# A change to a kernel

A Trainium2 kernel in raw Bass. Each change is traced through the code before it is run; then its result is given, and at the end why.

## The inputs

From the reference program:

~~~python
kernel_name = 'mk_decoder_postln_d2_seqx_r8_83b1b7'
~~~

The reference program's inputs, by name, type and shape:

~~~text
x: float32 [8, 128, 512]
ctx_4096: float32 [8, 128, 512]
L0_attn_Wq: float32 [512, 512]
L0_attn_bq: float32 [512]
L0_attn_Wk: float32 [512, 512]
L0_attn_bk: float32 [512]
L0_attn_Wv: float32 [512, 512]
L0_attn_bv: float32 [512]
L0_attn_Wo: float32 [512, 512]
L0_attn_bo: float32 [512]
L0_ffn_base_W: float32 [512, 512]
L0_ffn_gate_W: float32 [28, 512]
L0_ffn_lora_A: float32 [28, 8, 512]
L0_ffn_lora_B: float32 [28, 512, 8]
L1_attn_Wqkv: float32 [1536, 512]
L1_attn_q_ln_w: float32 [512]
L1_attn_q_ln_b: float32 [512]
L1_attn_k_ln_w: float32 [512]
L1_attn_k_ln_b: float32 [512]
L1_attn_Wout: float32 [512, 512]
L1_xattn_Wq: float32 [1536, 512]
L1_xattn_Wk: float32 [384, 512]
L1_xattn_Wv: float32 [384, 512]
L1_xattn_Wo: float32 [512, 1536]
L1_ffn_A: float32 [8, 16, 512]
L1_ffn_B: float32 [8, 512, 16]
L1_ffn_Wr: float32 [8, 512]
L1_ffn_br: float32 [8]
~~~

## The kernel

This version passes the check below. Parts that the changes do not touch are left out, as marked.

~~~python
from contextlib import ExitStack
import numpy as np
import concourse.bass as bass
from concourse import mybir
F32 = mybir.dt.float32
F32R = mybir.dt.float32r
BF16 = mybir.dt.bfloat16
ALU = mybir.AluOpType
ACT = mybir.ActivationFunctionType
AX = mybir.AxisListType.X
P = 128
B, L, D = 8, 128, 512
KT = D // P
SLOTS = 2
TRIPS = B // SLOTS
LAYERS = 6
# ... lines 17 to 25 left out
XH, XKV, XD = 16, 4, 96
XG = XH // XKV
# ... lines 28 to 32 left out
LH, LR = 8, 16
EPS = 1e-5
# ... lines 35 to 39 left out
def shape_constants():
# ... lines 41 to 56 left out
    hold = lambda m: np.concatenate([m[: L - 1], m[L - 1:].sum(0, keepdims=True)], 0)
# ... lines 58 to 70 left out
    scale, shift = np.zeros((P, 4)), np.zeros((P, 4))
    for which in range(2):
# ... lines 73 to 87 left out
def nth(trip, per_trip, j, before=0):
# ... lines 89 to 96 stand in the diff
        def sb(name, shape, dt=F32):
            at = place[0]
            place[0] += -(-(2 if dt == BF16 else 4) * int(np.prod(shape[1:])) // 32) * 32
            assert place[0] <= ARENA_END, (name, place[0])
            return nc.alloc_sbuf_tensor_at(name, shape, dt, offset=at)
        def sem(name):
            return es.enter_context(nc.semaphore(name))
        def per_slot(name):
            return [sem(f"{name}{s}") for s in range(SLOTS)]
        both = range(SLOTS)
# ... lines 107 to 109 left out
        NL = LH * LR + LH
        WORDS = 32832
        wr = sb("wr", [P, WORDS], F32R)
        def region(at, k, n, parts=P):
# ... lines 114 to 124 left out
        NXG = XG * XD
# ... lines 126 to 136 left out
        w_xq = [region(AT_XQ + g * 2 * KT * NXG, KT, NXG) for g in range(XKV)]
# ... lines 138 to 143 stand in the diff
        table = early("table", [P, 12 * P], SPARE + 32 * P)
        (DX, DC, DCS, DO, DOS, DL, I1, I2, E1, E2, O1, O2) = [table[:, i * P:(i + 1) * P] for i in range(12)]
        br_row = sb("br_row", [P, LH])
        ident = sb("ident", [P, P])
        ident16, causal16 = sb("ident16", [P, P], BF16), sb("causal16", [P, 2, PAD], BF16)
        small = sb("small_sb", [P, 8])
        row_scale, row_shift = small[:, 0:4], small[:, 4:8]
# ... lines 151 to 156 stand in the diff
        st = [sb(f"stats{s}", [P, 176]) for s in both]
        lag2 = [early(f"lag2_{s}", [P, KT, 8], SPARE + 44 * P + 32 * s) for s in both]
        gate2 = [early(f"gate2_{s}", [P, 8], SPARE + 44 * P + 64 + 8 * s) for s in both]
# ... lines 160 to 163 left out
        hTh = sb("hTh", [P, KT, SLOTS, 2, P], F32R)
        hTl = sb("hTl", [P, KT, SLOTS, 2, P], F32R)
        xk_split = sb("xk_split", [XD, SLOTS, 2, XT], F32R)
        bank = [[es.enter_context(nc.psum_tensor(f"bank{s}_{i}", [P, 512], F32)) for i in range(4)] for s in both]
# ... lines 168 to 171 left out
        def xb(trip, s):
            return x_all[:, trip * SLOTS + s, :]
        def view(s, at, n, parts=P):
            return tank[s][0:parts, at:at + n]
# ... lines 176 to 197 left out
        pr = [[view(1 - b % 2, 2048 + 512 * i, 512) for i in range(2)] for b in range(B)]
        pr[1] = sums_of[0][0:2]
# ... lines 200 to 206 stand in the diff
        xpT = [view(s, 2816, XG * XT) for s in both]
# ... lines 208 to 219 stand in the diff
            return xq_banks(trip, g)[0][:, :].rearrange("p (j s t) -> p j s t", j=2, s=SLOTS)
        def third_head(trip, g):
            return xq_banks(trip, g)[1][:, 0:XT].rearrange("p (s t) -> p s t", s=SLOTS)
# ... lines 223 to 231 left out
        w_split = sem("w_split")
        w_hi = sem("w_hi")
        w_hi_rest = sem("w_hi_rest")
# ... lines 235 to 241 stand in the diff
        xT_psum = per_slot("xT_psum")
        xT_hi = per_slot("xT_hi")
        xT_ready = per_slot("xT_ready")
        branch_psum = per_slot("branch_psum")
        ln_var = per_slot("ln_var")
        ln_rstd = per_slot("ln_rstd")
        x_ready = per_slot("x_ready")
# ... lines 249 to 294 left out
        mixture_ready = sem("mixture_ready")
# ... lines 296 to 298 left out
        mixed_ready = per_slot("mixed_ready")
# ... lines 300 to 305 stand in the diff
        xv_psum = per_slot("xv_psum")
# ... lines 307 to 309 left out
        xq_hi = sem("xq_hi")
        xq_ready = sem("xq_ready")
        xk_hi = per_slot("xk_hi")
        xks_ready = per_slot("xks_ready")
        xs_psum = per_slot("xs_psum")
# ... lines 315 to 325 left out
        FREE = len(raw)
# ... lines 327 to 332 left out
        BN, MV, RSTD, SHIFT = slice(0, 6), slice(6, 8), slice(8, 9), slice(9, 10)
        QKBN, QKMV, QKRSTD = slice(12, 24), slice(24, 28), slice(28, 30)
        NEGMAX, ROWMAX, ROWSUM = slice(32, 64), slice(64, 96), slice(96, 128)
        LAGNEG, LAGSUM = slice(128, 132), slice(132, 136)
        TOP2 = slice(136, 144)
        ONE_A, ONE_B, ONE_C = slice(144, 145), slice(145, 146), slice(146, 147)
# ... lines 339 to 352 stand in the diff
            first = c * CH // HT * HT + c % (HT // CH)
# ... lines 354 to 369 left out
        def batch(l, b, per=1, j=1):
            return (l * B + b) * per + j
        def step(l, i, per=1):
# ... lines 373 to 389 left out
        def halved(p):
# ... lines 391 to 396 stand in the diff
            return ap.bitcast(F32)
# ... lines 398 to 411 left out
        def all_tiles(name, at, k, n, parts=P):
# ... lines 413 to 428 left out
                    + [(a["w_al"].rearrange("p k n -> p (k n)"), KT * NL, P, AT_AL, KT * NL)] + all_tiles("w_bl", AT_BL, 1, D))
        PIECES_XQ = [PIECES_XV + KT + j * (KT + NXG // P) for j in range(XKV - 1)]
        PIECES_XO = [PIECES_XQ[g] + KT for g in range(XKV - 1)] + [PIECES_XQ[2] + KT + NXG // P]
        PIECES_FF = PIECES_XO[3] + NXG // P + 2
# ... lines 433 to 439 left out
        def _(sp):
# ... lines 441 to 444 left out
            def fetch(pieces, trip, per_trip, before, which):
                for p, (src, n, parts, _, _) in list(enumerate(pieces))[which]:
                    sp.wait_ge(w_split, nth(trip, per_trip, FREE + p - 1, before))
                    sp.dma_start(raw[p % 2][0:parts, 0:n], src).then_inc(raw_loaded[p % 2], 16)
            def load_context(src, b, s):
                sp.dma_start(cin[s][:, :], row(src, b)).then_inc(c_loaded[s], 16)
# ... lines 451 to 457 stand in the diff
            sp.dma_start(raw_w0(0), a["w0_q"]).then_inc(ld_w0[0], 16)
            for i, n in enumerate(("bq", "bk")):
                sp.dma_start(by_column[i], a[n].partition_broadcast(P)).then_inc(ld_c, 16)
# ... lines 461 to 525 left out
            sp.wait_ge(shift_ready, 2 * B)
            for i, n in enumerate(("qw", "qb", "kw", "kb")):
                sp.dma_start(by_column[i], a[n].partition_broadcast(P)).then_inc(ld_rows, 16)
# ... lines 529 to 541 stand in the diff
        def _(pe):
            mm = nc.tensor.matmul
            def mm3(dst, lhs, rhs, start, stop):
                mm(dst, lhs[1], rhs[0], start=start, stop=False)
                mm(dst, lhs[0], rhs[1], start=False, stop=False)
                return mm(dst, lhs[0], rhs[0], start=False, stop=stop)
            def pair(w, *at):
                return w[0][at], w[1][at]
# ... lines 550 to 563 stand in the diff
                    return
# ... lines 565 to 762 left out
            def mixture_period(k):
# ... lines 764 to 772 left out
# ... lines 773 to 779 stand in the diff
                    shifted_sum(k - 1)
            def gates_and_rank(trip, s):
                pe.wait_ge(xT_ready[s], turned(trip, MOE))
# ... lines 783 to 814 left out
            def cross_kept_values(trip, s, n):
                t = 1 - n
                if n > 0:
# ... lines 818 to 824 stand in the diff
# ... lines 825 to 829 left out
            def cross_q(trip, g, tiles_of_q=range(XG - 1)):
                for j in tiles_of_q:
                    if j == 0:
# ... lines 833 to 838 stand in the diff
                        out_rows = xq_banks(trip, g)[j // 2][:, j % 2 * XT:(j % 2 + 1) * XT]
                        ins = mm3(out_rows, pair(w_xq[g], ALL, k, slice(j * P, (j + 1) * P)),
                                  (hTh[:, k, :, 1, :], hTl[:, k, :, 1, :]), k == 0, k == KT - 1)
                    if j > 0:
                        ins.then_inc(xq_psum, 1)
# ... lines 844 to 873 left out
            def cross_out(trip, s, g):
                pe.wait_ge(xo_ready[s], nth(trip, XKV, g + 1))
                pe.wait_ge(w_split, FREE + PIECES_XO[g] + XG * XD // P)
                n = XG * XD // P
                for m in range(n):
                    ins = mm3(bank[s][3][:, :], (hTh[:, m, s, 0, :], hTl[:, m, s, 0, :]), pair(w_xo, ALL, g * n + m),
                              g == 0 and m == 0, g == XKV - 1 and m == n - 1)
                if g == XKV - 1:
# ... lines 882 to 905 stand in the diff
# ... lines 906 to 937 left out
            pe.wait_ge(w_split, FREE + PIECES_MOE)
            each(gates_and_rank, 0)
            each(base, 0)
# ... lines 941 to 953 stand in the diff
            each(gates_and_rank, 2)
            for i in range(FIRST + 1, FIRST + 3):
# ... lines 956 to 962 stand in the diff
# ... lines 963 to 969 left out
# ... lines 970 to 976 stand in the diff
            ins.then_inc(xT_psum[1], 1)
# ... lines 978 to 989 left out
            pe.wait_ge(w_split, FREE + PIECES_XV + KT)
            for s in (1, 0):
                cross_kept_values(0, s, 0)
# ... lines 993 to 1038 stand in the diff
                copy(x_place(l, b)[0], tiles(m_bank[u % 2][:, :])).then_inc(x_rows_hi, 1)
# ... lines 1040 to 1043 left out
            def qk_split(l, i, b):
# ... lines 1045 to 1050 left out
                for e in range(2):
                    ins = av(qk[b % RING][:, 2 * i + e, :, :], tiles(m_bank[u % 2][:, :]), ACT.Identity,
                             bias=row_shift[:, 2 * i + e:2 * i + e + 1], scale=row_scale[:, 2 * i + e:2 * i + e + 1])
# ... lines 1054 to 1156 left out
            def gated_split(trip, s):
                act.wait_ge(mixedT_psum[s], mix(trip, MOE))
                copy(hTh[0:GH * ER, 0:2, s, 0, :], tiles(bank[s][2][0:GH * ER, 0:2 * P], 2)).then_inc(inner_hi[s], 1)
# ... lines 1160 to 1165 stand in the diff
                elif trip == 0:
                    act.wait_ge(v_ready, batch(1, B - 1))
                copy(hTh[:, :, s, 0, :], tiles(cin[s][:, :])).then_inc(inner_hi[s], 1)
# ... lines 1169 to 1177 left out
            def cross_kept_values(trip, s, n):
# ... lines 1179 to 1183 left out
                copy(xv[s][:, t * NKV:(t + 1) * NKV], bank_of_xv(trip, s, n)[:, 0:NKV]).then_inc(xv_ready[s], 1)
            def cross_q(trip, g):
                n = nth(trip, 2 * XKV, 2 * g)
# ... lines 1187 to 1192 stand in the diff
                act.wait_ge(xq_psum, n + 2)
                copy(fourth[2 * NARROW:XD], third_head(trip, g)[XD:P]).then_inc(xq_fourth, 1)
                copy(hi[:, 2, :, :], third_head(trip, g)[0:XD])
                act.wait_ge(xq_fourth, nth(trip, XKV, g + 1))
                copy(hi[:, 3, :, :], fourth).then_inc(xq_hi, 1)
# ... lines 1198 to 1202 left out
            def cross_probs(trip, s, g):
                if (trip, s, g) == (0, 1, 0):
                    act.wait_ge(xs_psum[s], 2)
                for i in range(2):
                    act.wait_ge(xmax_ready[s], nth(trip, 2 * XKV, 2 * g + i + 1))
                    for j in range(2):
                        h = 2 * i + j
                        ins = av(xp[s][:, h * XT:(h + 1) * XT], bank[s][i][:, j * XT:(j + 1) * XT], ACT.Exp,
                                 bias=st[s][:, NEGMAX.start + h:NEGMAX.start + h + 1], scale=XD ** -0.5,
# ... lines 1212 to 1217 left out
            def route_exp(trip, s):
                act.wait_ge(mixmax_ready[s], mix(trip, FF))
                av(st[s][:, EIGHT], st[s][:, EIGHT], ACT.Exp, bias=st[s][:, ONE_A], scale=1.0,
# ... lines 1221 to 1236 stand in the diff
            for i in range(FIRST, DRAIN + 1):
# ... lines 1238 to 1260 left out
                context_spectrum(3, i)
# ... lines 1262 to 1300 stand in the diff
            attention_step(1, DRAIN + 2)
# ... lines 1302 to 1308 left out
            o_split(1, B - 1)
# ... lines 1310 to 1338 stand in the diff
            for i in range(FREE):
                nc.gpsimd.memset(raw[i][:, 0:1], 0.0).then_inc(w_split, 1)
# ... lines 1341 to 1343 left out
            def steps_done(ins):
                pool_taken[0] += 1
                ins.then_inc(pool_step, 1)
                pool.wait_ge(pool_step, pool_taken[0])
            def hold():
                pool.nop(nofuse=True)
# ... lines 1350 to 1401 left out
            def rstd(y, trip, s):
                pool.wait_ge(ln_var[s], seq(trip, y))
                nc.gpsimd.tensor_tensor(st[s][:, RSTD], st[s][:, MV][:, 1:2], half[:, 0:1], ALU.pow
                                        ).then_inc(ln_rstd[s], 1)
                if y in NORMED_BY_ACT:
                    pool.wait_ge(ln_rstd[s], normed(trip, y, 1))
# ... lines 1408 to 1417 stand in the diff
                nc.gpsimd.tensor_tensor(lo, src, f32(hi), ALU.subtract).then_inc(w_split, 1)
            def split(pieces, p, trip, per_trip, before, alone):
# ... lines 1420 to 1425 left out
            def each(step, *args):
                for s in both:
                    step(*args, s) if step is rstd else step(args[0], s, *args[1:])
# ... lines 1429 to 1558 left out
            for p in range(2 * KT, 2 * KT + XG * XD // P):
                split(rest, p, 0, 0, PIECES_XV, PIECES_ALONE)
# ... lines 1561 to 1575 stand in the diff
# ... lines 1576 to 1578 left out
            def steps_done(y, trip, ins):
                taken[0] += 1
                ins.then_inc(dve_step, 1)
# ... lines 1582 to 1589 stand in the diff
# ... lines 1590 to 1674 left out
            def attention_step(l, i):
# ... lines 1676 to 1695 left out
                for n, kind in enumerate("qk"):
                    if of_step(i, kind) is not None:
# ... lines 1698 to 1706 stand in the diff
                var = st[s][:, MV][:, 1:2]
                v.tensor_scalar(var, var, EPS, None, ALU.add).then_inc(ln_var[s], 1)
# ... lines 1709 to 1744 left out
            def add_mixture(b):
# ... lines 1746 to 1753 left out
                var = st[s][:, LAGMV][:, 1:2]
# ... lines 1755 to 1770 left out
            def gated(trip, s):
# ... lines 1772 to 1775 left out
                steps_done(MOE, trip, v.reciprocal(st[s][:, ONE_C], st[s][:, ONE_B]))
                steps_done(MOE, trip, v.tensor_scalar(e, e, st[s][:, ONE_C], 16.0 / ER, ALU.mult, ALU.mult))
# ... lines 1778 to 1789 stand in the diff
                hi, lo = xq_of(trip, g)
                dve.wait_ge(xq_hi, nth(trip, XKV, g + 1))
                v.tensor_tensor(lo[:, 0:2, :, :], two_heads(trip, g)[0:XD], f32(hi[:, 0:2, :, :]), ALU.subtract)
                v.tensor_tensor(lo[:, 2, :, :], third_head(trip, g)[0:XD], f32(hi[:, 2, :, :]), ALU.subtract)
                v.tensor_tensor(lo[:, 3, :, :], fourth, f32(hi[:, 3, :, :]), ALU.subtract).then_inc(xq_ready, 1)
            def cross_split(trip, s, g):
                dve.wait_ge(xk_hi[s], nth(trip, XKV, g + 1))
                v.tensor_tensor(xks[s][1], xkT[s][:, g * XT:(g + 1) * XT], f32(xks[s][0]), ALU.subtract).then_inc(xks_ready[s], 1)
# ... lines 1798 to 1817 left out
            def cross_heads(trip, s, g):
                dve.wait_ge(xo_hi[s], nth(trip, XKV, g + 1))
                n = XG * XD // P
                v.tensor_tensor(hTl[:, 0:n, s, 0, :], tiles(bank[s][0][:, 0:XG * XD], n), f32(hTh[:, 0:n, s, 0, :]), ALU.subtract
                                ).then_inc(xo_ready[s], 1)
# ... lines 1823 to 1829 stand in the diff
                dve.wait_ge(mixexp_ready[s], mix(trip, FF))
# ... lines 1831 to 1868 stand in the diff
# ... lines 1869 to 1882 left out
# ... lines 1883 to 1919 stand in the diff
            weighed(1, B - 2)
# ... lines 1921 to 1929 left out
# ... lines 1930 to 1955 stand in the diff
def kernel(**inputs):
# ... lines 1957 to 1960 left out
    turned = i["ctx_4096"].transpose(0, 2, 1).reshape(B, KT, P, L).transpose(0, 2, 1, 3).reshape(B, P, D)
# ... lines 1962 to 1992 left out
~~~

## The check

Each version is built for the chip and then run in the instruction-level simulator with its race detector on. The run must end, and the outputs must be finite and agree with the reference within bounds. A version can fail by a data race, a semaphore race, a deadlock, NaN or inf, wrong values, a read of memory that it has not written, or a refusal by the build. The simulator fills memory that was never written with NaN and refuses most reads of bytes that still belong to an earlier tile.

## Change 1, to the kernel above

~~~diff
--- before.py
+++ after.py
@@ -89,8 +89,7 @@
     return trip * per_trip + (j + before)
 def decoder(nc, a, out):
     A0, AC, MOE, A1, XA, FF = range(LAYERS)
-    NORMED_BY_ACT = (MOE, FF)
-    TURNED = {MOE: 0, XA: 1, FF: 2}
+    NORMED_BY_ACT = (MOE,)
     es = ExitStack()
     with es:
         place = [ARENA]
@@ -138,6 +137,7 @@
         w_xk = region(AT_XK, KT, NKV)
         w_xv, w_xo = region(AT_XV, KT, NKV), region(AT_XO, NXO, D)
         w_al, w_bl = region(AT_AL, KT, NL), region(AT_BL, 1, D)
+        at_raw = place[0]
         raw = [sb(f"raw{i}", [P, max(PIECE, KT * NL)]) for i in range(2)]
         def early(name, shape, at):
             return nc.alloc_sbuf_tensor_at(name, shape, F32, offset=ARENA + 4 * at)
@@ -151,6 +151,7 @@
         half = sb("half", [P, 2])
         scratch = sb("scratch", [P, H])
         x_all = sb("x_all", [P, B, D])
+        at_cin = place[0]
         cin = [sb(f"cin{s}", [P, D]) for s in both]
         at_tank = place[0]
         tank = [sb(f"tank{s}", [P, TANK]) for s in both]
@@ -200,7 +201,7 @@
         lagv = [view(1 - s, 3072, 512) for s in both]
         lage = [view(1 - s, 3584, 512) for s in both]
         hg = [view(0, 256 * s, NE * ER) for s in both]
-        low = [view(s, 0, P) for s in both]
+        low = [view(0, 3840 + s * P, P) for s in both]
         xkT = [view(s, 0, XKV * XT, XD) for s in both]
         xv = [view(s, 1024, 2 * NKV) for s in both]
         xp = [view(s, 1792, XG * XT) for s in both]
@@ -208,12 +209,14 @@
         xq_parts = [wr[0:XD, at:at + XG * XT].rearrange("p (j s t) -> p j s t", j=XG, s=SLOTS) for at in (AT_AL, AT_BL)]
         first_xq = [nc.alloc_sbuf_tensor_at(f"first_xq{i}", [XD, XG, SLOTS, P], F32R, offset=at_tank + 4 * (TANK + 1792 + i * XG * XT))
                     [:, :, :, :] for i in range(2)]
+        later_xq = [nc.alloc_sbuf_tensor_at(f"later_xq{i}", [XD, XG, SLOTS, P], F32R, offset=at)[:, :, :, :]
+                    for i, at in enumerate((at_raw, at_cin))]
         fourth = view(1, 3840, XT, XD).rearrange("p (s t) -> p s t", s=SLOTS)
         xks = [(xk_split[:, s, 0, :], xk_split[:, s, 1, :]) for s in both]
         places = ([(j * WIDE // P, j * WIDE % P, j, 0, WIDE) for j in range(4)]
                   + [(4 * WIDE // P, j * NARROW, j, WIDE, NARROW) for j in range(4)])
         def xq_of(trip, g):
-            return first_xq if (trip, g) == (0, 0) else xq_parts
+            return later_xq if trip > 0 else first_xq if g == 0 else xq_parts
         def xq_banks(trip, g):
             return bank[0][2], bank[0][0] if (trip, g) == (0, 0) else bank[1][2]
         def two_heads(trip, g):
@@ -235,7 +238,6 @@
         dve_step = sem("dve_step")
         x_loaded = per_slot("x_loaded")
         x_rest = sem("x_rest")
-        ld_small = sem("ld_small")
         c_loaded = per_slot("c_loaded")
         stored = per_slot("stored")
         x_biased = sem("x_biased")
@@ -300,6 +302,13 @@
         mixedT_psum = per_slot("mixedT_psum")
         mixedT_ready = per_slot("mixedT_ready")
         inner_hi = per_slot("inner_hi")
+        low_hi = sem("low_hi")
+        cross_added = sem("cross_added")
+        ff_psum = sem("ff_psum")
+        ff_added = sem("ff_added")
+        ff_var = sem("ff_var")
+        ff_rstd = sem("ff_rstd")
+        ff_ready = sem("ff_ready")
         cT_ready = per_slot("cT_ready")
         xk_psum = sem("xk_psum")
         xk_ready = sem("xk_ready")
@@ -339,14 +348,20 @@
         EIGHT = slice(148, 156)
         LAGBN, LAGMV, LAGRSTD, LAGSHIFT = slice(160, 166), slice(166, 168), slice(168, 169), slice(169, 170)
         def seq(trip, y, j=1):
-            return nth(trip, 1, j, {A0: 0, MOE: 1, A1: 2, XA: 3, FF: 4}[y] * TRIPS)
+            return nth(trip, 1, j, {A0: 0, MOE: 1, A1: 2, XA: 3}[y] * TRIPS)
         def branched(trip, y, j=1):
-            return nth(trip, 1, j, {MOE: 0, XA: 1, FF: 2}[y] * TRIPS)
-        def turned(trip, y, ahead=0):
-            return nth(trip, 1, 1 + ahead, TURNED[y] * TRIPS)
+            return nth(trip, 1, j, {MOE: 0, XA: 1}[y] * TRIPS)
+        def turned(trip, y):
+            if y == MOE:
+                return trip + 1
+            if y == XA:
+                return TRIPS + max(1, 2 * trip)
+            return TRIPS + 2 * trip + (3 if trip + 1 < TRIPS else 2)
+        def inner(trip, y):
+            return nth(trip, 1, 1, {MOE: 0, XA: 1}[y] * TRIPS)
         def normed(trip, y, j):
-            per_trip = [0 if z in (A0, AC, A1) else 2 if z in NORMED_BY_ACT else 1 for z in range(LAYERS)]
-            return nth(trip, per_trip[y], j, TRIPS * sum(per_trip[:y]))
+            per_trip = {MOE: 2, XA: 1}[y]
+            return nth(trip, per_trip, j, {MOE: 0, XA: 2}[y] * TRIPS)
         def one_of(trip):
             return nth(trip, 1, 1)
         def heads_of(c):
@@ -391,6 +406,8 @@
             return len([q for q in HALVED if q < p])
         def shared(i):
             return i // STEPS, i % STEPS % 2, i % STEPS // 2
+        def row_of(trip, s, per=1, j=1):
+            return nth(trip * SLOTS + s, per, j)
         def mix(trip, y):
             return nth(trip, 1, 1, TRIPS if y == FF else 0)
         def f32(ap):
@@ -451,7 +468,7 @@
             def context_used(trip, s):
                 sp.wait_ge(cT_ready[s], one_of(trip))
             def store(trip, s):
-                sp.wait_ge(x_ready[s], seq(trip, FF))
+                sp.wait_ge(ff_ready, row_of(trip, s))
                 sp.dma_start(row(out, trip * SLOTS + s), xb(trip, s)).then_inc(stored[s], 16)
             load_x(0)
             sp.dma_start(ident[:, :], a["masks"][:, 0:P]).then_inc(ld_masks, 16)
@@ -529,13 +546,19 @@
             fetch(pieces, 0, 0, PIECES_A0, slice(B + 4, None))
             self_attention(1)
             fetch(pieces_from_A1(), 0, 0, PIECES_XV, slice(2, None))
-            for t in range(TRIPS - 1):
-                for s in both:
-                    context_used(t, s)
-                    load_context(a["ctxT"], (t + 1) * SLOTS + s, s)
             for t in range(TRIPS):
                 for s in both:
-                    store(t, s)
+                    if t + 1 < TRIPS:
+                        context_used(t, s)
+                        if t > 0:
+                            for e in both:
+                                sp.wait_ge(xs_psum[e], nth(t, 2 * XKV, 2 * XKV))
+                        load_context(a["ctxT"], (t + 1) * SLOTS + s, s)
+                for s in both:
+                    if t > 0:
+                        store(t - 1, s)
+            for s in both:
+                store(TRIPS - 1, s)
             for s in both:
                 sp.wait_ge(stored[s], 16 * TRIPS)
         @block.tensor
@@ -550,14 +573,13 @@
             ALL = slice(None)
             def xT(s, k):
                 return hTh[:, k, s, 1, :], hTl[:, k, s, 1, :]
-            def x_to_features(trip, s, y, ahead, b):
-                t, of = (0, y + 1) if trip + ahead == TRIPS else (trip + ahead, y)
-                if of - 1 == AC:
-                    pe.wait_ge(mixture_ready, t * SLOTS + s + 1)
+            def x_to_features(trip, s, y, b):
+                if y == MOE:
+                    pe.wait_ge(mixture_ready, trip * SLOTS + s + 1)
                 else:
-                    pe.wait_ge(x_ready[s], seq(t, of - 1))
+                    pe.wait_ge(x_ready[s], seq(trip, {XA: A1, FF: XA}[y]))
                 for m in range(KT):
-                    ins = nc.tensor.transpose(bank[s][b][:, m * P:(m + 1) * P], xb(t, s)[:, m * P:(m + 1) * P], ident[:, :])
+                    ins = nc.tensor.transpose(bank[s][b][:, m * P:(m + 1) * P], xb(trip, s)[:, m * P:(m + 1) * P], ident[:, :])
                 ins.then_inc(xT_psum[s], 1)
             def bank_taken(u):
                 if u < 2:
@@ -773,7 +795,7 @@
                 if k == B - 1:
                     pe.wait_ge(ctxf_ready, 2 * B)
                     pe.wait_ge(lagf_ready, 2 * (B - 1))
-                    each(x_to_features, 0, MOE, 0, 2)
+                    each(x_to_features, 0, MOE, 2)
                 if 2 <= k < B - 1:
                     shifted_sum(k - 2)
                 if k >= B - 2:
@@ -818,7 +840,7 @@
                     pe.wait_ge(xv_ready[s], nth(trip, 2, 1))
                     pe.wait_ge(cT_ready[s], one_of(trip))
                 elif trip > 0:
-                    pe.wait_ge(ln_var[s], seq(trip, XA, 0))
+                    pe.wait_ge(cross_added, row_of(trip - 1, s))
                 if trip == 0 and n == 0:
                     pe.wait_ge(exp_ready, step(1, B * STEPS - 1, 2))
                 if trip == 0 and n > 0 and s > 0:
@@ -833,6 +855,8 @@
                         for s in both:
                             pe.wait_ge(xT_ready[s], turned(trip, XA))
                         pe.wait_ge(xq_ready, nth(trip, XKV, g))
+                        if trip > 1 and g == 0:
+                            pe.wait_ge(ff_added, row_of(trip - 2, 1))
                         if g > 0:
                             pe.wait_ge(w_split, FREE + PIECES_XQ[g - 1] + KT)
                     for k in range(KT):
@@ -882,24 +906,21 @@
                     ins.then_inc(branch_psum[s], 1)
             def routes_and_low(trip, s):
                 pe.wait_ge(xT_ready[s], turned(trip, FF))
+                if trip == 0:
+                    pe.wait_ge(w_split, FREE + PIECES_FF)
                 for k in range(KT):
-                    ins = mm3(bank[s][0][:, 0:NL], xT(s, k), pair(w_al, ALL, k), k == 0, k == KT - 1)
+                    ins = mm3(bank[s][2][:, 0:NL], xT(s, k), pair(w_al, ALL, k), k == 0, k == KT - 1)
                 ins.then_inc(mix_psum[s], 1)
             def low_to_rank(trip, s):
                 pe.wait_ge(mixed_ready[s], mix(trip, FF))
                 nc.tensor.transpose(bank[s][2][:, 0:P], low[s], ident[:, :]).then_inc(mixedT_psum[s], 1)
             def heads_out(trip, s):
                 pe.wait_ge(mixedT_ready[s], mix(trip, FF))
-                mm3(bank[s][3][:, :], (hTh[:, 0, s, 0, :], hTl[:, 0, s, 0, :]), pair(w_bl, ALL, 0), True, True).then_inc(branch_psum[s], 1)
+                mm3(bank[s][2][:, :], (hTh[:, KT - 1, s, 0, :], hTl[:, KT - 1, s, 0, :]), pair(w_bl, ALL, 0), True, True
+                    ).then_inc(ff_psum, 1)
             def each(step, trip, *args):
                 for s in both:
                     step(trip, s, *args)
-            def last_layer(trip, more):
-                each(routes_and_low, trip)
-                if more:
-                    each(x_to_features, trip, FF, 1, 1)
-                each(low_to_rank, trip)
-                each(heads_out, trip)
             pe.wait_ge(ld_masks, 16)
             for i in range(FIRST, DRAIN):
                 attention_step(0, i)
@@ -941,13 +962,13 @@
             lag_weights_to_lags(B - 1)
             lag_spectrum(B - 1)
             each(gated_to_rank, 0)
-            each(x_to_features, 0, MOE, 1, 0)
+            each(x_to_features, 1, MOE, 0)
             each(experts_out, 0)
             each(gates_and_rank, 1)
             each(base, 1)
             shifted_sum(B - 1)
             each(gated_to_rank, 1)
-            each(x_to_features, 1, MOE, 1, 0)
+            each(x_to_features, 2, MOE, 0)
             each(experts_out, 1)
             pe.wait_ge(w_split, FREE + PIECES_QKV1)
             attention_step(1, FIRST)
@@ -956,7 +977,7 @@
                 attention_step(1, i)
             each(base, 2)
             each(gated_to_rank, 2)
-            each(x_to_features, 2, MOE, 1, 0)
+            each(x_to_features, 3, MOE, 0)
             each(experts_out, 2)
             for i in range(FIRST + 3, FIRST + 5):
                 attention_step(1, i)
@@ -970,7 +991,7 @@
             maxima_turned(1, B - 1)
             scores(1, DRAIN)
             pe.wait_ge(max_ready, step(1, B * STEPS - 1, 2))
-            x_to_features(0, 0, XA, 0, 2)
+            x_to_features(0, 0, XA, 2)
             pe.wait_ge(x_ready[1], seq(0, A1))
             for m in range(KT):
                 ins = nc.tensor.transpose(bank[0][0][:, m * P:(m + 1) * P], xb(0, 1)[:, m * P:(m + 1) * P], ident[:, :])
@@ -993,46 +1014,56 @@
             cross_kept_values(0, 1, 1)
             attention_out(1, B - 1)
             for trip in range(TRIPS):
-                if trip > 0:
+                more, behind = trip + 1 < TRIPS, trip > 0
+                if behind:
                     cross_q(trip, 0)
                     each(cross_kept_values, trip, 0)
                 cross_keys(trip)
-                if trip > 0:
+                if behind:
                     cross_kept_values(trip, 1, 1)
                 cross_kept_values(trip, 0, 1)
                 for g in range(XKV):
                     each(cross_scores, trip, g)
                     if g + 1 < XKV:
                         cross_q(trip, g + 1)
-                    else:
-                        each(x_to_features, trip, XA, 1, 2)
+                    elif behind:
+                        each(routes_and_low, trip - 1)
                     if g > 0:
                         each(cross_out, trip, g - 1)
+                    if g + 2 == XKV and behind:
+                        pe.wait_ge(xq_ready, nth(trip, XKV, XKV))
+                        each(x_to_features, trip - 1, FF, 2)
                     each(cross_probsT, trip, g)
                     each(cross_values, trip, g)
-                each(cross_out, trip, XKV - 1)
-            pe.wait_ge(w_split, FREE + PIECES_FF)
-            for trip in range(TRIPS - 1):
-                last_layer(trip, True)
-            last_layer(TRIPS - 1, False)
+                if behind:
+                    each(low_to_rank, trip - 1)
+                if more:
+                    each(x_to_features, trip + 1, XA, 1)
+                cross_out(trip, 0, XKV - 1)
+                if behind:
+                    each(heads_out, trip - 1)
+                cross_out(trip, 1, XKV - 1)
+            each(x_to_features, TRIPS - 1, FF, 1)
+            pe.wait_ge(ff_added, row_of(TRIPS - 2, 1))
+            each(routes_and_low, TRIPS - 1)
+            each(low_to_rank, TRIPS - 1)
+            each(heads_out, TRIPS - 1)
         @block.scalar
         def _(act):
             av = nc.scalar.activation
             copy = nc.scalar.copy
-            def xT_split(trip, s, y, ahead, b):
-                act.wait_ge(xT_psum[s], turned(trip, y, ahead))
+            def xT_split(trip, s, y, b):
+                act.wait_ge(xT_psum[s], turned(trip, y))
                 copy(hTh[:, :, s, 1, :], tiles(bank[s][b][:, :])).then_inc(xT_hi[s], 1)
-            def norm_x(y, trip, s):
-                act.wait_ge(ln_rstd[s], normed(trip, y, 2))
+            def norm_x(trip, s):
+                act.wait_ge(ln_rstd[s], normed(trip, MOE, 2))
                 av(xb(trip, s), xb(trip, s), ACT.Identity, bias=st[s][:, SHIFT], scale=st[s][:, RSTD]).then_inc(x_ready[s], 1)
             def split_hi(pieces, p, trip, per_trip, done):
                 src, hi, _ = halves(pieces, p)
                 act.wait_ge(raw_loaded[p % 2], loaded_piece(p, trip, per_trip, done))
                 copy(hi, src).then_inc(w_hi, 1)
-            def close_layer(y, trip):
-                for s in both:
-                    if y in NORMED_BY_ACT:
-                        norm_x(y, trip, s)
+            def close_layer(trip):
+                each(norm_x, trip)
             def x_rows_split(l, b):
                 u = m_uses[l, "x", b]
                 act.wait_ge(m_full[u % 2], u // 2 + 1)
@@ -1160,6 +1191,8 @@
             def context_split(trip, s):
                 act.wait_ge(c_loaded[s], nth(trip, 16, 16, 16 * TRIPS))
                 act.wait_ge(branch_psum[s], branched(trip, XA, 0))
+                if trip > 1:
+                    act.wait_ge(ff_psum, row_of(trip - 2, s))
                 if trip == 0 and s == 0:
                     u = m_uses[1, "o", B - 1]
                     act.wait_ge(m_full[u % 2], u // 2 + 1)
@@ -1187,6 +1220,8 @@
                 hi = xq_of(trip, g)[0]
                 act.wait_ge(xq_psum, n + 1)
                 act.wait_ge(xq_ready, nth(trip, XKV, g))
+                if (trip, g) == (1, 0):
+                    act.wait_ge(w_split, FREE + PIECES_FF)
                 copy(hi[:, 0:2, :, :], two_heads(trip, g)[0:XD])
                 for j in range(2):
                     copy(fourth[j * NARROW:(j + 1) * NARROW], two_heads(trip, g)[XD:P, j])
@@ -1221,16 +1256,13 @@
                    accum_out=st[s][:, ONE_B]).then_inc(mixexp_ready[s], 1)
             def low_split(trip, s):
                 act.wait_ge(mixedT_psum[s], mix(trip, FF))
-                copy(hTh[:, 0, s, 0, :], bank[s][2][:, 0:P]).then_inc(inner_hi[s], 1)
+                copy(hTh[:, KT - 1, s, 0, :], bank[s][2][:, 0:P]).then_inc(low_hi, 1)
+            def ff_norm(trip, s):
+                act.wait_ge(ff_rstd, row_of(trip, s, 2, 2))
+                av(xb(trip, s), xb(trip, s), ACT.Identity, bias=st[s][:, LAGSHIFT], scale=st[s][:, LAGRSTD]).then_inc(ff_ready, 1)
             def each(step, trip, *args):
                 for s in both:
                     step(trip, s, *args)
-            def last_layer(trip, more):
-                each(route_exp, trip)
-                if more:
-                    each(xT_split, trip, FF, 1, 1)
-                each(low_split, trip)
-                close_layer(FF, trip)
             x_rows_split(0, 0)
             for i in range(2):
                 first_weights(i)
@@ -1262,39 +1294,39 @@
             piece_hi(4)
             for k in range(2, B):
                 mixture_period(k)
-            each(xT_split, 0, MOE, 0, 2)
+            each(xT_split, 0, MOE, 2)
             lag_weights(B - 1)
             norm_mixture(B - 4)
             each(gate_exp, 0)
             lag_weightsT(B - 1)
             lag_spectrum(B - 1)
             each(gated_split, 0)
-            each(xT_split, 0, MOE, 1, 0)
+            each(xT_split, 1, MOE, 0)
             norm_mixture(B - 3)
-            close_layer(MOE, 0)
+            close_layer(0)
             each(gate_exp, 1)
             each(gated_split, 1)
-            each(xT_split, 1, MOE, 1, 0)
+            each(xT_split, 2, MOE, 0)
             norm_mixture(B - 2)
             norm_mixture(B - 1)
             attention_step(1, FIRST)
-            close_layer(MOE, 1)
+            close_layer(1)
             each(gate_exp, 2)
             for i in range(FIRST + 1, FIRST + 3):
                 attention_step(1, i)
             each(gated_split, 2)
-            each(xT_split, 2, MOE, 1, 0)
+            each(xT_split, 3, MOE, 0)
             for i in range(FIRST + 3, FIRST + 5):
                 attention_step(1, i)
-            close_layer(MOE, 2)
+            close_layer(2)
             each(gate_exp, 3)
             for i in range(FIRST + 5, FIRST + 7):
                 attention_step(1, i)
             each(gated_split, 3)
-            close_layer(MOE, 3)
+            close_layer(3)
             for i in range(START + 1, DRAIN + 1):
                 attention_step(1, i)
-            xT_split(0, 0, XA, 0, 2)
+            xT_split(0, 0, XA, 2)
             act.wait_ge(xT_psum[1], turned(0, XA))
             copy(hTh[:, :, 1, 1, :], tiles(bank[0][0][:, :])).then_inc(xT_hi[1], 1)
             attention_step(1, DRAIN + 1)
@@ -1310,29 +1342,39 @@
             cross_kept_values(0, 1, 1)
             context_split(0, 0)
             for trip in range(TRIPS):
-                if trip > 0:
+                more, behind = trip + 1 < TRIPS, trip > 0
+                if behind:
                     each(context_split, trip)
                     cross_q(trip, 0)
                     each(cross_kept_values, trip, 0)
                 cross_keys(trip)
                 each(cross_split, trip, 0)
-                if trip > 0:
+                if behind:
                     cross_kept_values(trip, 1, 1)
                 cross_kept_values(trip, 0, 1)
+                if trip > 1:
+                    each(ff_norm, trip - 2)
                 for g in range(XKV):
                     each(cross_probs, trip, g)
                     if g + 1 < XKV:
                         cross_q(trip, g + 1)
-                    else:
-                        each(xT_split, trip, XA, 1, 2)
+                    elif behind:
+                        each(route_exp, trip - 1)
                     for s in both:
                         if g + 1 < XKV:
                             cross_split(trip, s, g + 1)
+                        if g + 2 == XKV and behind and s == 0:
+                            each(xT_split, trip - 1, FF, 2)
                         cross_heads(trip, s, g)
-                close_layer(XA, trip)
-            for trip in range(TRIPS - 1):
-                last_layer(trip, True)
-            last_layer(TRIPS - 1, False)
+                if behind:
+                    each(low_split, trip - 1)
+                if more:
+                    each(xT_split, trip + 1, XA, 1)
+            each(xT_split, TRIPS - 1, FF, 1)
+            each(ff_norm, TRIPS - 2)
+            each(route_exp, TRIPS - 1)
+            each(low_split, TRIPS - 1)
+            each(ff_norm, TRIPS - 1)
         @block.gpsimd
         def _(pool):
             nc.gpsimd.memset(half[:, :], -0.5).then_inc(consts_ready, 1)
@@ -1408,10 +1450,13 @@
                     hold()
                     nc.gpsimd.tensor_scalar(st[s][:, SHIFT], st[s][:, MV][:, 0:1], st[s][:, RSTD], -1.0, ALU.mult, ALU.mult
                                             ).then_inc(ln_rstd[s], 1)
-            def rstd_qk(trip, s):
-                pool.wait_ge(qk_var[s], one_of(trip))
-                nc.gpsimd.tensor_tensor(st[s][:, QKRSTD], st[s][:, QKMV].rearrange("p (a b) -> p a b", b=2)[:, :, 1],
-                                        half[:, 0:2], ALU.pow).then_inc(qk_rstd[s], 1)
+            def ff_rows(trip, s):
+                pool.wait_ge(ff_var, row_of(trip, s))
+                nc.gpsimd.tensor_tensor(st[s][:, LAGRSTD], st[s][:, LAGMV][:, 1:2], half[:, 0:1], ALU.pow).then_inc(ff_rstd, 1)
+                pool.wait_ge(ff_rstd, row_of(trip, s, 2, 1))
+                hold()
+                nc.gpsimd.tensor_scalar(st[s][:, LAGSHIFT], st[s][:, LAGMV][:, 0:1], st[s][:, LAGRSTD], -1.0, ALU.mult, ALU.mult
+                                        ).then_inc(ff_rstd, 1)
             def split_lo(pieces, p, trip, per_trip, done):
                 src, hi, lo = halves(pieces, p)
                 pool.wait_ge(w_hi, nth(trip, per_trip, p + 1, done))
@@ -1561,15 +1606,16 @@
             norm_rows(A1, B - 1)
             for p in range(2 * KT + XG * XD // P, len(rest) - 2):
                 split(rest, p, 0, 0, PIECES_XV, PIECES_ALONE)
-            for trip in range(TRIPS - 1):
-                each(rstd, XA, trip)
             for s in both:
-                pool.wait_ge(xs_psum[s], 2 * XKV * TRIPS)
+                pool.wait_ge(xs_psum[s], 2 * XKV)
             for p in range(len(rest) - 2, len(rest)):
                 split(rest, p, 0, 0, PIECES_XV, PIECES_ALONE)
-            each(rstd, XA, TRIPS - 1)
             for trip in range(TRIPS):
-                each(rstd, FF, trip)
+                if 0 < trip < TRIPS - 1:
+                    each(ff_rows, trip - 1)
+                each(rstd, XA, trip)
+            each(ff_rows, TRIPS - 2)
+            each(ff_rows, TRIPS - 1)
         @block.vector
         def _(dve):
             v = nc.vector
@@ -1582,8 +1628,8 @@
                 dve.wait_ge(dve_step, taken[0])
             def hold():
                 dve.nop(nofuse=True)
-            def xT_split(trip, s, y, ahead, b):
-                dve.wait_ge(xT_hi[s], turned(trip, y, ahead))
+            def xT_split(trip, s, y, b):
+                dve.wait_ge(xT_hi[s], turned(trip, y))
                 v.tensor_tensor(hTl[:, :, s, 1, :], tiles(bank[s][b][:, :]), f32(hTh[:, :, s, 1, :]), ALU.subtract
                                 ).then_inc(xT_ready[s], 1)
             def x_rows_rest(l, b):
@@ -1698,9 +1744,17 @@
                         (biased, clipped)[l](n, b + 2)
                         if l == 1 and i < 0:
                             token_moments(n, b + 2)
-            def residual(y, trip, s, at):
-                dve.wait_ge(branch_psum[s], branched(trip, y))
-                steps_done(y, trip, v.tensor_tensor(xb(trip, s), bank[s][at][:, :], xb(trip, s), ALU.add))
+            def residual(trip, s):
+                dve.wait_ge(branch_psum[s], branched(trip, MOE))
+                steps_done(MOE, trip, v.tensor_tensor(xb(trip, s), bank[s][3][:, :], xb(trip, s), ALU.add))
+                moments(MOE, trip, s)
+            def cross_add(trip, s):
+                dve.wait_ge(branch_psum[s], branched(trip, XA))
+                v.tensor_tensor(xb(trip, s), bank[s][3][:, :], xb(trip, s), ALU.add).then_inc(cross_added, 1)
+            def cross_moments(trip, s):
+                dve.wait_ge(cross_added, row_of(trip, s))
+                moments(XA, trip, s)
+            def moments(y, trip, s):
                 steps_done(y, trip, v.bn_stats(st[s][:, BN], xb(trip, s)))
                 hold()
                 steps_done(y, trip, v.bn_aggr(st[s][:, MV], st[s][:, BN]))
@@ -1778,12 +1832,12 @@
                 v.tensor_tensor(hg[s].rearrange("p (e r) -> p e r", e=NE), bank[s][0][:, NE:NG].rearrange("p (e r) -> p e r", e=NE),
                                 e.unsqueeze(2).broadcast_to([P, NE, ER]), ALU.mult).then_inc(mixed_ready[s], 1)
             def gated_split(trip, s):
-                dve.wait_ge(inner_hi[s], turned(trip, MOE))
+                dve.wait_ge(inner_hi[s], inner(trip, MOE))
                 n = GH * ER
                 v.tensor_tensor(hTl[0:n, 0:2, s, 0, :], tiles(bank[s][2][0:n, 0:2 * P], 2), f32(hTh[0:n, 0:2, s, 0, :]),
                                 ALU.subtract).then_inc(mixedT_ready[s], 1)
             def context_split(trip, s):
-                dve.wait_ge(inner_hi[s], turned(trip, XA))
+                dve.wait_ge(inner_hi[s], inner(trip, XA))
                 v.tensor_tensor(hTl[:, :, s, 0, :], tiles(cin[s][:, :]), f32(hTh[:, :, s, 0, :]), ALU.subtract
                                 ).then_inc(cT_ready[s], 1)
             def cross_q(trip, g):
@@ -1823,7 +1877,7 @@
             def routes(trip, s):
                 dve.wait_ge(mix_psum[s], mix(trip, FF))
                 e = st[s][:, EIGHT]
-                steps_done(FF, trip, v.tensor_tensor(e, bank[s][0][:, LH * LR:NL], br_row[:, :], ALU.add))
+                steps_done(FF, trip, v.tensor_tensor(e, bank[s][2][:, LH * LR:NL], br_row[:, :], ALU.add))
                 steps_done(FF, trip, v.tensor_reduce(st[s][:, ONE_C], e, AX, ALU.max))
                 v.tensor_scalar(st[s][:, ONE_A], st[s][:, ONE_C], -1.0, None, ALU.mult).then_inc(mixmax_ready[s], 1)
             def routed(trip, s):
@@ -1831,38 +1885,36 @@
                 e = st[s][:, EIGHT]
                 steps_done(FF, trip, v.reciprocal(st[s][:, ONE_C], st[s][:, ONE_B]))
                 steps_done(FF, trip, v.tensor_scalar(e, e, st[s][:, ONE_C], LH * 32.0 / LR, ALU.mult, ALU.mult))
-                v.tensor_tensor(low[s].rearrange("p (h r) -> p h r", h=LH), bank[s][0][:, 0:LH * LR].rearrange("p (h r) -> p h r", h=LH),
+                v.tensor_tensor(low[s].rearrange("p (h r) -> p h r", h=LH), bank[s][2][:, 0:LH * LR].rearrange("p (h r) -> p h r", h=LH),
                                 e.unsqueeze(2).broadcast_to([P, LH, LR]), ALU.mult).then_inc(mixed_ready[s], 1)
             def low_split(trip, s):
-                dve.wait_ge(inner_hi[s], turned(trip, FF))
-                v.tensor_tensor(hTl[:, 0, s, 0, :], bank[s][2][:, 0:P], f32(hTh[:, 0, s, 0, :]), ALU.subtract
+                dve.wait_ge(low_hi, row_of(trip, s))
+                v.tensor_tensor(hTl[:, KT - 1, s, 0, :], bank[s][2][:, 0:P], f32(hTh[:, KT - 1, s, 0, :]), ALU.subtract
                                 ).then_inc(mixedT_ready[s], 1)
+            def ff_add(trip, s):
+                dve.wait_ge(ff_psum, row_of(trip, s))
+                v.tensor_tensor(xb(trip, s), bank[s][2][:, :], xb(trip, s), ALU.add).then_inc(ff_added, 1)
+            def ff_moments(trip, s):
+                dve.wait_ge(ff_added, row_of(trip, s))
+                steps_done(FF, trip, v.bn_stats(st[s][:, LAGBN], xb(trip, s)))
+                steps_done(FF, trip, v.bn_aggr(st[s][:, LAGMV], st[s][:, LAGBN]))
+                var = st[s][:, LAGMV][:, 1:2]
+                v.tensor_scalar(var, var, EPS, None, ALU.add).then_inc(ff_var, 1)
             def each(step, trip, *args):
                 for s in both:
                     step(trip, s, *args)
-            def norm_x(y, trip, s):
-                dve.wait_ge(ln_rstd[s], normed(trip, y, 1))
+            def norm_x_of_cross(trip, s):
+                dve.wait_ge(ln_rstd[s], normed(trip, XA, 1))
                 v.tensor_scalar(xb(trip, s), xb(trip, s), st[s][:, MV][:, 0:1], st[s][:, RSTD], ALU.subtract, ALU.mult
                                 ).then_inc(x_ready[s], 1)
-            def close_layer(y, trip, at):
-                for s in both:
-                    residual(y, trip, s, at)
-                for s in both:
-                    if y not in NORMED_BY_ACT:
-                        norm_x(y, trip, s)
+            def close_layer(trip):
+                each(residual, trip)
             x_rows_rest(0, 0)
             for i in range(2):
                 first_weights(i)
             dve.wait_ge(ld_masks, 16)
             dve.wait_ge(ld_c, 16 * EARLY)
             tables()
-            def last_layer(trip, more):
-                each(routes, trip)
-                each(routed, trip)
-                if more:
-                    each(xT_split, trip, FF, 1, 1)
-                each(low_split, trip)
-                close_layer(FF, trip, 3)
             for i in range(FIRST, DRAIN + 1):
                 attention_step(0, i)
             sums_turned(0, B - 2)
@@ -1883,37 +1935,37 @@
             for k in range(2, B):
                 mixture_period(k)
             add_mixture(B - 3)
-            each(xT_split, 0, MOE, 0, 2)
+            each(xT_split, 0, MOE, 2)
             each(top_gates, 0)
             add_mixture(B - 2)
             each(gated, 0)
             each(gated_split, 0)
-            each(xT_split, 0, MOE, 1, 0)
-            close_layer(MOE, 0, 3)
+            each(xT_split, 1, MOE, 0)
+            close_layer(0)
             each(top_gates, 1)
             each(gated, 1)
             add_mixture(B - 1)
             each(gated_split, 1)
-            each(xT_split, 1, MOE, 1, 0)
+            each(xT_split, 2, MOE, 0)
             attention_step(1, FIRST)
-            close_layer(MOE, 1, 3)
+            close_layer(1)
             each(top_gates, 2)
             for i in range(FIRST + 1, FIRST + 3):
                 attention_step(1, i)
             each(gated, 2)
             each(gated_split, 2)
-            each(xT_split, 2, MOE, 1, 0)
-            close_layer(MOE, 2, 3)
+            each(xT_split, 3, MOE, 0)
+            close_layer(2)
             for i in range(FIRST + 3, FIRST + 5):
                 attention_step(1, i)
             each(top_gates, 3)
             each(gated, 3)
             attention_step(1, FIRST + 5)
             each(gated_split, 3)
-            close_layer(MOE, 3, 3)
+            close_layer(3)
             for i in range(START, DRAIN + 1):
                 attention_step(1, i)
-            xT_split(0, 0, XA, 0, 2)
+            xT_split(0, 0, XA, 2)
             dve.wait_ge(xT_hi[1], turned(0, XA))
             v.tensor_tensor(hTl[:, :, 1, 1, :], tiles(bank[0][0][:, :]), f32(hTh[:, :, 1, 1, :]), ALU.subtract).then_inc(xT_ready[1], 1)
             sums_turned(1, B - 2)
@@ -1930,26 +1982,50 @@
             context_split(0, 0)
             row_moments(1, B - 1)
             for trip in range(TRIPS):
-                if trip > 0:
+                more, behind = trip + 1 < TRIPS, trip > 0
+                if behind:
                     each(context_split, trip)
+                    each(norm_x_of_cross, trip - 1)
                     cross_q(trip, 0)
                 each(cross_split, trip, 0)
                 for g in range(XKV):
                     each(cross_max, trip, g)
+                    if g + 1 == XKV and behind:
+                        each(routes, trip - 1)
                     each(cross_norm, trip, g)
+                    if g + 1 < XKV:
+                        cross_q(trip, g + 1)
                     each(cross_probsT, trip, g)
-                    if g + 1 == XKV:
-                        each(xT_split, trip, XA, 1, 2)
-                    else:
-                        cross_q(trip, g + 1)
+                    if g + 1 == XKV and behind:
+                        each(routed, trip - 1)
                     for s in both:
                         if g + 1 < XKV:
                             cross_split(trip, s, g + 1)
+                        if g + 2 == XKV and behind:
+                            xT_split(trip - 1, s, FF, 2)
                         cross_heads(trip, s, g)
-                close_layer(XA, trip, 3)
-            for trip in range(TRIPS - 1):
-                last_layer(trip, True)
-            last_layer(TRIPS - 1, False)
+                if behind:
+                    each(low_split, trip - 1)
+                if more:
+                    each(xT_split, trip + 1, XA, 1)
+                    if behind:
+                        each(ff_add, trip - 1)
+                    each(cross_add, trip)
+                    if behind:
+                        each(ff_moments, trip - 1)
+                    each(cross_moments, trip)
+            for s in both:
+                cross_add(TRIPS - 1, s)
+                cross_moments(TRIPS - 1, s)
+            each(norm_x_of_cross, TRIPS - 1)
+            each(ff_add, TRIPS - 2)
+            each(xT_split, TRIPS - 1, FF, 1)
+            each(ff_moments, TRIPS - 2)
+            each(routes, TRIPS - 1)
+            each(routed, TRIPS - 1)
+            each(low_split, TRIPS - 1)
+            each(ff_add, TRIPS - 1)
+            each(ff_moments, TRIPS - 1)
 def features_first(w):
     n, k = w.shape
     return np.ascontiguousarray(w.T.reshape(k // P, P, n).transpose(1, 0, 2))
~~~

### Trace

1. Hunks in order.
- `NORMED_BY_ACT` loses FF; `TURNED` goes.
- `at_raw`, `at_cin`; `later_xq` overlays raw and cin. `low` moves to tank[0] at 3840. `xq_of` picks by trip.
- `ld_small` goes; `low_hi`, `cross_added`, `ff_psum`, `ff_added`, `ff_var`, `ff_rstd`, `ff_ready` come.
- `seq`, `branched`, `turned`, `inner`, `normed`, `row_of` recount.
- SP: context loads wait on `xs_psum`; stores wait on `ff_ready`.
- PE: FF of trip-1 runs inside cross trip, in bank[s][2]; XA transposes use bank[s][1]; low uses tile KT-1 of hTh/hTl.
- ACT: matching splits, `ff_norm`, new waits in `context_split` and `cross_q`.
- Pool: `ff_rows`, `rstd_qk` removed, last two pieces split earlier.
- DVE: `cross_add`, moments, norm, `ff_add`, `ff_moments`; `cross_q` before `cross_probsT`.

2. `xT_psum[s]` counts. MOE gives 1 to 4. XA 0 gives 5, and `turned(0, XA)` = 4+max(1,0) = 5. In trip 0 XA 1 gives 6 = 4+2. Trip 1: FF 0 gives 7 = 4+0+3, XA 2 gives 8 = 4+4. Trip 2: FF 1 is 9, XA 3 is 10. Trip 3: FF 2 is 11 = 4+4+3. Tail: FF 3 is 12 = 4+6+2. ACT and DVE split in this order, so `xT_hi` and `xT_ready` agree.

3. Other counts. `seq(trip, XA)` = 12+trip+1 follows three groups of four. `branched(1, XA, 0)` = 5: four MOE plus one XA. `inner(trip, XA)` = 4+trip+1, and low now uses `low_hi`. `normed(trip, XA, 1)` = 8+trip+1, because MOE gives 2 per trip. `row_of(t, s, 2, 2)` = 2(2t+s)+2 matches Pool's two increments per row, s=0 then s=1. Each new semaphore has one producing engine, in row order, so no foreign increment can satisfy a wait.

4. Is `later_xq` large enough and alone? One part is 4·2·128·4 = 4096 bytes. LH=8, LR=16 give NL=136, so each raw is at least 4·136·4 = 2176 bytes, 4352 for both. cin is 2·2048 = 4096 bytes exactly. Both fit, on 96 partitions. No arena space is added.

5. Does hi at raw overwrite a piece still in use? ACT waits `w_split >= FREE + PIECES_FF` at (1, 0) before its first write. `PIECES_FF` includes the two final pieces, and the lo subtraction from raw carries the increment. Can that wait hang? Pool waits `xs_psum[s] >= 8`, which trip 0's four score groups reach, then splits the two. SP's fetch of piece p needs only pieces up to p-2, so both loads can be issued before that. No cycle. The same wait protects AT_AL and AT_BL: `xq_parts` is now read only in trip 0, last by scores, done at 8.

6. Does lo at cin collide with context data? DVE writes lo for trip 1 after `each(context_split, trip)`, which waits `inner_hi`, so ACT's read and the DMA before it are over. The next load, for t=1, waits both `xs_psum[e] >= 16`, so all PE readers are done. For t=0 no lo lies in cin. Repeated g inside a trip: ACT passes both `cross_probs(trip, s, g)`, whose `xmax_ready` follows scores(g), before writing g+1; DVE passes `cross_max`. Closed.

7. Bank[s][2] through trip 1. `cross_q(1, 3)` uses banks [0][2] and [1][2]; PE waits `xq_ready >= 8`, then transposes x(0). DVE reaches `cross_q(trip, 3)` before `cross_probsT(2)`, so PE blocked ahead of its probsT does not deadlock DVE; ACT issues its `cross_q` right after `cross_probs(2)`. `routes_and_low` waits `xT_ready` 7, after both split reads. `low_to_rank` waits `mixed_ready`, after DVE's last read of the low columns. `heads_out` waits `mixedT_ready`, after both low splits. Trip 2's `cross_q(2, 0)` waits `ff_added >= row_of(0, 1)` = 2, after both adds have read. The tail waits `row_of(2, 1)` before `routes_and_low(3)`. No bank conflict shown.

8. Bank[s][1] for XA: PE has passed `cross_values` of g=3 and the scores there have been read by exp. The next `cross_q(trip+1, 0)` waits both `xT_ready` before any keys are written. The body of `cross_probsT` is left out; values consume its copied output `xpT`, so its bank must have been read by then. The XA split overwrites hT[..., s, 1] only after PE has passed both `routes_and_low`, its last readers.

9. Tile KT-1 of hT[..., s, 0]. n = 4·96/128 = 3, so heads occupy tiles 0 to 2. ACT `low_split` comes after trip's context was used. `context_split(2)` waits `ff_psum >= row_of(0, s)` and `branch_psum`, so tile 3 and tiles 0 to 2 have been read. Bank[s][3] accumulates crosses only; `cross_kept_values` waits `cross_added` of the previous trip.

10. Tank and statistics. xpT ends at 2816+1024 = 3840; low takes tank[0] 3840 to 4096; `fourth` lies in tank[1]. No overlap. LAGMV of ff(t) is read by `ff_rows(t)` and LAGRSTD by `ff_norm(t)`. For `ff_moments(3)`: ff_psum needs ACT's `low_split(3)`, which follows `ff_norm(2)`, which waits `ff_rstd` from ff_rows(2). For t=0 and 1, `ff_norm(t)` precedes trip t+2's exps, which DVE needs before its trip-end moments. MV and RSTD of cross are touched by no FF code.

11. x rows. `ff_add(trip-1)` follows `heads_out`, itself after PE's transpose of that row and after `norm_x_of_cross`. The norm waits `ln_rstd` and the moments wait `cross_added`. `ff_moments` waits `dve_step` after each dependent step, which the Trainium skill demands between dependent Vector instructions ("VectorE: DVE Perf Modes": the drain does not make read-after-write safe). Pool holds and waits `ff_rstd` before reading LAGRSTD.

12. Circular waits at the trip end. Pool: trip 1 does ff_rows(0), then rstd(XA, 1); DVE emits ff_moments(0) before cross_moments(1). Trip 3: rstd(XA, 3), then ff_rows(2), as DVE does. PE: low_to_rank, XA transposes, cross_out(0), heads_out, cross_out(1); ACT and DVE reach both low splits before the XA split. Route chain at g=3: mix_psum, `routes`, `route_exp`, `routed` stand in compatible orders. SP: store(0) needs ff_norm(0) in trip 2, after context 2, which SP loaded first. No cycle.

13. Removed `ld_small` and `rstd_qk` could be named only in left-out lines; no printed line does. Operands: Pool touches only SBUF, and PSUM reads by DVE have one PSUM input.

14. Forecast: a pass. The riskiest access is the lo half over cin, closed by `sp.wait_ge(xs_psum[e], nth(t, 2 * XKV, 2 * XKV))`; next is bank[s][2] reuse, closed by the `ff_added` wait. The remaining doubt sits in the left-out bodies of keys, scores and probsT.

Verdict before the run: it passes the check (chance of passing: 80 in 100).

### Result

The version failed with a data race.

~~~text
RaceCondition: Single-core race (core 0)
WRITE(later_xq1_104) without proper synchronization with prior op READ(cin0_61) which is DVE instruction #901, but this WRITE is only synchronized with DVE instructions through #900.
Prior Instruction I-12261 : DVE TensorTensor wait:S[inner_hi0]>=6 out=[dt.float32r@hTl_79_set:[[2048, 128], [512, 4], [1, 128]]] in=[dt.float32@cin0_61_set:[[512, 128], [1, 512]], dt.float32@hTh_78_set:[[2048, 128], [512, 4], [1, 128]]] op=AluOpType.subtract  update:S[cT_ready0]++1
Current Instruction I-12269 : DVE TensorTensor wait:S[xq_hi]>=5 out=[dt.float32r@later_xq1_104_set:[[1024, 96], [1, 512]]] in=[dt.float32@bank0_2_set:[[512, 96], [1, 512]], dt.float32@later_xq0_103_set:[[1024, 96], [1, 512]]] op=AluOpType.subtract 
~~~

## Trying a fix

Step 6 clears this very place and is wrong. The prior READ, I-12261, waits `inner_hi0` >= 6; `inner(1, XA)` is 4 + 1 + 1, so it is trip 1's `context_split` for slot 0, DVE #901. The WRITE, I-12269, waits `xq_hi` >= 5, which is `nth(1, XKV, 1)`: the first subtraction of `cross_q(1, 0)`, whose 512 words of `lo` fill `cin0`. The two later ones fill `cin1`.

`inner_hi` proves ACT's read and the load finished, not DVE's own read. That subtraction ends by raising `cT_ready`, on which DVE never waits; its program order alone is no completion, and the waits reach only #900. The `later_xq` line, placing part 1 at `at_cin`, set it off.

The repair needs both slots' `cT_ready` at `one_of(trip)` before `lo` is written. At DVE's `cross_q`, for `g == 0` of later trips, it covers both halves of the overlay each trip.

~~~diff
--- before.py
+++ after.py
@@ -1843,4 +1843,7 @@
             def cross_q(trip, g):
                 hi, lo = xq_of(trip, g)
+                if trip > 0 and g == 0:
+                    for s in both:
+                        dve.wait_ge(cT_ready[s], one_of(trip))
                 dve.wait_ge(xq_hi, nth(trip, XKV, g + 1))
                 v.tensor_tensor(lo[:, 0:2, :, :], two_heads(trip, g)[0:XD], f32(hi[:, 0:2, :, :]), ALU.subtract)
~~~

Both `context_split` subtractions of the trip now complete before any of the three writes to `lo`, so `cin0` and `cin1` are closed in trips 1 to 3. Both increments precede the waits in DVE's own stream, and the next ones come later there, so neither a deadlock nor a semaphore race should follow. No space is added. The remaining risk is a second fault behind the first, in the later FF overlap or the left-out bodies. Chance of passing: 75 in 100.

The patched version passed the check.

The run confirms the cause: with both `cT_ready` waits the race is gone and no second fault shows; the patched version was not run on a chip. The patch cures the fault and keeps the overlay. It gives up only DVE's freedom to start those writes before its context reads complete. "DVE never waits" reaches too far: no printed DVE line waits on `cT_ready`, but parts of that block are left out. No other printed place needs mending.

## Why change 1 failed

The rule, from the check's message, is that an overwrite by one DVE instruction must be synchronised with an earlier DVE instruction's read, even though both run on the same engine. Before the change this needed nothing here: trip 1's lo half lay in `wr` at `AT_BL`, apart from `cin`.

Harm on a chip is unlikely: the Trainium skill's tensor engine page calls the Vector queue strict FIFO, and three DVE operations stand between each read and its overwrite. The stale same-engine case that the Trainium skill's Vector engine page reports as measured is a read after a write, not an overwrite after a read.

The trace in hindsight. Step 6 went wrong. It said that DVE writes lo "after `each(context_split, trip)`, which waits `inner_hi`, so ACT's read and the DMA before it are over". That sentence holds as far as it goes, but it leaves out DVE's own read of `cin`, so the step's "Closed." does not follow. Following `xq_hi` back through the printed lines of `cross_q` on ACT and PE would have shown no `cT_ready` wait before the write. PE's printed wait on it stands in `cross_kept_values`, which comes after `cross_q(trip, 0)` in the trip loop.

Step 11 cited the need for semaphores between dependent Vector instructions, yet the same question was not put to the new overlay. Step 14 named the `xs_psum` wait in SP as closing the risk over cin; that line keeps the next DMA from overwriting PE's operands, and does nothing for DVE's context read before lo is written. The patched version differs from the failing one only by the added waits.

To carry over. When a new buffer is laid over an old one, trace every reader of the old bytes to the first new write, including readers on the writing engine itself: for this check each compute reader needs a semaphore chain that counts its completion, or that of a later compute instruction or drain of the same engine, or, for readers on the writing engine itself, an explicit drain, not only its place in the queue.
